# A change to a kernel

A Trainium2 kernel in raw Bass. Each change is traced through the code before it is run; then its result is given, and at the end why.

## The inputs

From the reference program:

~~~python
kernel_name = 'mk_prb_d1_jaxref_r8_866db7'
~~~

The reference program's inputs, by name, type and shape:

~~~text
L0_attn_x: float32 [8, 512, 128]
L0_attn_w_qkv: float32 [128, 3072]
L0_attn_w_out: float32 [1024, 128]
L0_attn_b_out: float32 [128]
L0_attn_logit_scale: float32 [16, 1, 1]
L0_ffn_Wqkv: float32 [6, 128, 3072]
L0_ffn_q_scale: float32 [6, 64]
L0_ffn_k_scale: float32 [6, 64]
L0_ffn_Wo: float32 [6, 1024, 128]
L0_ffn_ln_g: float32 [6, 128]
L0_ffn_ln_b: float32 [6, 128]
L0_ffn_W1: float32 [6, 128, 682]
L0_ffn_b1: float32 [6, 682]
L0_ffn_W2: float32 [6, 341, 128]
L0_ffn_b2: float32 [6, 128]
~~~

## The kernel

This version passes the check below. Parts that the changes do not touch are left out, as marked.

~~~python
from contextlib import ExitStack
import numpy as np
import concourse.bass as bass
from concourse import mybir
P = 128
ALU = mybir.AluOpType
ACT = mybir.ActivationFunctionType
F32 = mybir.dt.float32
I32 = mybir.dt.int32
BF16 = mybir.dt.bfloat16
X = mybir.AxisListType.X
DIM = 128
H, DH = 16, 64
PAIRS = H // 2
INNER = H * DH
WIN = 32
KEYS = 2 * WIN
CST = 3 * 128 + KEYS
SEQ = 512
NU = SEQ // P
NW = P // WIN
QK_SCALE = 8.0
MAX_LOG_SCALE = float(np.log(1.0 / 0.01))
NORM_FLOOR = 1e-24
EPS = 1e-5
FH = int(DIM * 4 * 2 / 3)
CH = [P, P, FH - 2 * P]
NC = len(CH)
ONES_ROW = 96
NEG = -1e30
ROOT_CONSTS = (3.0, 12.0, 768.0)
ROOT_SCALE = 8192.0
RS = 11
RS_POOL = 12
STEPS = PAIRS * NU
NB_ = 8
FOLD = {(0, 3): 0, (1, 0): 1, (1, 2): 2, (1, 3): 3}
class Turn:
    def __init__(self, l, b, c, v, first=False, last=False):
        self.l, self.b, self.c, self.v, self.first, self.last = l, b, c, v, first, last
        self.static = isinstance(b, int)
        self.t = l * (NB_ * NU) + b * NU + c
        self.f1, self.f2 = l * NB_ + b - 1, l * NB_ + b - 2
        self.ahead = v if not self.static or b < NB_ - 1 else 1 - v
    def has(self, k):
        if not self.static:
            return True
        n = self.b * NU + self.c + k
        return (not self.first or n >= 0) and (not self.last or n < NB_ * NU)
    def ffn(self, d):
        if not self.static:
            return True
        return (not self.first or self.b >= d) and (not self.last or self.b - d < NB_)
    def first_batch(self):
        return self.static and self.b == 0
    def finishes(self):
        return self.last and not (self.static and self.b < 2)
    def turn_of(self, b, c):
        return self.static and self.b == b and self.c == c
    def batch(self, d):
        return (self.b + d) % NB_ if self.static else self.b + d
def build(nc, x_in, consts, a_logit, a_bout, a_wqk, a_wv, a_wo, l_wqk, l_wv, l_wo, l_scale, l_w1, l_w2, l_small, out, xd, accd, vd):
    NB = x_in.shape[0]
    L = l_w1.shape[0]
    NBLK = NB * NU
    assert NB == NB_ and L % 2 == 0
    x_dram = x_in.rearrange("b (k p) d -> p (b k) d", p=P)
    out_dram = out.rearrange("b (k p) d -> b p k d", p=P)
    with ExitStack() as ctx:
        def sb(name, shape, dt=F32):
            return ctx.enter_context(nc.sbuf_tensor(name, shape, dt))
        credits = {}
        def sem(name, credit=0):
            s = ctx.enter_context(nc.semaphore(name))
            credits[name] = (s, credit)
            return s
        def at(name, n):
            return n + credits[name][1]
        x = sb("x", [P, NBLK * DIM])
        acc = sb("acc", [P, NBLK * DIM])
# ... lines 81 to 87 left out
        sq = sb("sq", [P, 2 * INNER])
# ... lines 89 to 96 left out
        wm = sb("wm", [P, 4 * INNER])
        wv = sb("wv", [P, PAIRS, DIM])
        wo = sb("wo", [P, PAIRS, DIM])
        cst = sb("cst", [P, CST])
        tab = sb("tab", [P, 2, NU, 2, DH])
# ... lines 102 to 110 left out
        rt = sb("rt", [P, 2 * H])
# ... lines 112 to 114 left out
        sc = sb("sc", [P, H])
        boutb = sb("boutb", [P, DIM])
        st = sb("st", [P, NU, 6])
        agg = sb("agg", [P, NU, 2])
        mv = sb("mv", [P, NBLK, 2])
        av = sb("av", [P, NBLK])
        rstd = sb("rstd", [P, NBLK])
        artmp = sb("artmp", [P, NBLK])
        ass = sb("ass", [P, NU * 4])
        arn = sb("arn", [P, NU * 4])
        art = sb("art", [P, NU * 4])
# ... lines 126 to 128 left out
        fhalf = sb("fhalf", [P, NU])
        frn = sb("frn", [P, NU])
        frt = sb("frt", [P, NU])
        xsh = sb("xsh", [P, NU, DIM])
# ... lines 133 to 137 left out
        fh = sb("fh", [P, NC, SEQ])
# ... lines 139 to 141 left out
        wqkL = (wm[:, 0:2 * INNER], acc[:, 0:2 * INNER])
        mhL = tuple(a[:, 2 * INNER:4 * INNER].rearrange("p (h d) -> p h d", h=H) for a in (wm, acc))
        wqkA = wqkL[0].rearrange("p (a c) -> p a c", a=PAIRS)
        eA = t12[:].rearrange("p (j s k) -> p j s k", j=NU, s=2)
        pTA = kpad[:].rearrange("p h c -> p (h c)")[:, 0:4 * NU * SEQ].rearrange("p (v s k q) -> p v s k q", v=2, s=2, k=SEQ // WIN)
        qkA = qn[:].rearrange("p (v u c) -> p v u c", v=2, u=NU)
        qTA, kTA = (qk[:].rearrange("p (i v c) -> p i v c", i=2, v=2)[:, i] for i in range(2))
# ... lines 149 to 151 left out
        ones = pT[:].rearrange("p n h q -> p (n h q)")[:, SEQ:2 * SEQ]
        rdenA = pT[:].rearrange("p n h q -> p (n h q)")[:, 0:SEQ]
        rB = pn[:, SEQ:2 * SEQ]
        vrep = (y[:], wm[:, 2 * INNER:4 * INNER].rearrange("p (k d) -> p k d", k=SEQ // WIN))
        oTA = es[:].rearrange("p (v c) -> p v c", v=2)
        xnn = pn[:, 0:SEQ]
        fnt = xnT[:]
        fg = qk[:, 0:SEQ]
        fxn = qk[:, 3 * SEQ:4 * SEQ]
        ps = ctx.enter_context(nc.psum_tensor("ps", [P, 8 * 512], F32))
        def bank(n, w=1):
            return ps[:, 512 * n:512 * (n + w)]
        pool0, pool1, pool2, pool3 = bank(0, 2), bank(2, 2), bank(4, 2), bank(6, 2)
        ps_x = bank(1)
        ps_q, ps_k, ps_v, ps_w = bank(4), bank(5), bank(6), bank(7)
        ps_heads = bank(4, 4).rearrange("p (g c) -> p g c", g=NW)
        ps_o = ps[:, 0:DIM]
        s_ld = sem("s_ld")
        s_wa = sem("s_wa")
        s_wq = sem("s_wq")
        s_wvo = sem("s_wvo")
        s_w1 = sem("s_w1")
        s_w2 = sem("s_w2")
        s_xd = sem("s_xd")
        s_accd = sem("s_accd")
        s_accr = sem("s_accr")
        s_wqs = sem("s_wqs")
        s_avg = sem("s_avg")
        s_mask = sem("s_mask")
        s_row = sem("s_row")
        s_zero = sem("s_zero")
        s_sc = sem("s_sc")
        s_m = sem("s_m")
        s_msb = sem("s_msb")
        s_tab = sem("s_tab")
        s_rs = sem("s_rs")
        l_fl = sem("l_fl")
        l_gs = sem("l_gs")
        l_rs = sem("l_rs")
        a_st = sem("a_st")
        a_mv = sem("a_mv")
        a_mvc = sem("a_mvc", 1)
        a_xn = sem("a_xn")
        a_xcp = sem("a_xcp", 1)
        a_xt = sem("a_xt")
# ... lines 197 to 206 left out
        a_dev = sem("a_dev")
# ... lines 208 to 217 left out
        a_e = sem("a_e")
# ... lines 219 to 223 left out
        a_y = sem("a_y")
# ... lines 225 to 262 left out
        f_zero = sem("f_zero")
# ... lines 264 to 280 left out
        def keys(odd, u):
            rows = slice(odd * DH, (odd + 1) * DH)
            return (kpad[rows].rearrange("p (a s) c -> p a s c", s=2)[:, :, odd, WIN + u * P:WIN + (u + 1) * P],
                    pool2[rows].rearrange("p (h c) -> p h c", h=PAIRS))
        def layers(eng, turn):
            def layer(l, v, first=False, last=False):
                for b in range(-1 if first else 0, 2):
                    for c in range(NU):
                        turn(Turn(l, b, c, v, first, last))
                with eng.Fori(2, NB - 1) as b:
                    for c in range(NU):
                        turn(Turn(l, b, c, v, first, last))
                for b in range(NB - 1, NB + 2 if last else NB):
                    for c in range(NU):
                        turn(Turn(l, b, c, v, first, last))
            layer(0, 0, first=True)
            with eng.Fori(0, L // 2 - 1) as pair:
                layer(pair * 2 + 1, 1)
                layer(pair * 2 + 2, 0)
            layer(L - 1, 1, last=True)
        def periods(b, first, last):
            for a in range(-2 if first else 0, PAIRS + 2 if last else PAIRS):
                yield a, b * PAIRS + a, lambda d, a=a: (not first or a + d >= 0) and (not last or a + d < PAIRS)
        def all_batches(eng, attend):
            attend(0, True, False)
            with eng.Fori(1, NB - 1) as b:
                attend(b, False, False)
            attend(NB - 1, False, True)
        def past(eng, s, n):
            if not (isinstance(n, int) and n <= 0):
                eng.wait_ge(s, n)
        def fold_part(s):
            if s.static and s.b == -1:
                return 0, 0, s.c
            if s.static and not s.last and (s.b, s.c) in FOLD:
                return s.l + 1, 1 - s.v, FOLD[s.b, s.c]
            return None
        def slot(h):
            return h % 2 * PAIRS + h // 2
        def heads(ap, n):
            return ap.rearrange("p (h d) -> p h d", h=n)
        def newton(pool, done, count, root, half, tmp, steps=range(RS_POOL), scaled=False):
            for step in steps:
                const = root_const[:, step // 4] if scaled else c15[:, 0:root.shape[-1]]
                to, a, b, op = ((tmp, root, root, ALU.mult), (tmp, tmp, half, ALU.mult),
                                (tmp, const, tmp, ALU.subtract), (root, root, tmp, ALU.mult))[step % 4]
                if step:
                    pool.wait_ge(done, count * RS_POOL + step)
                nc.gpsimd.tensor_tensor(to, a, b, op).then_inc(done, 1)
        def rsqrt(src, dst, tmp, calls, pre, const):
            steps = [0]
            def link(ins):
                steps[0] += 1
                ins.then_inc(s_rs, 1)
                if steps[0] < RS:
                    nc.vector.wait_ge(s_rs, calls * RS + steps[0])
            link(nc.vector.tensor_scalar(src[1], src[0], const, None, pre))
            v = src[1]
            link(nc.vector.tensor_scalar(dst.bitcast(I32), v.bitcast(I32), -0.5, float(0x5F3759DF), ALU.mult, ALU.add))
            for _ in range(3):
                link(nc.vector.scalar_tensor_tensor(out=tmp, in0=dst, scalar=-0.5, in1=dst, op0=ALU.mult, op1=ALU.mult))
                link(nc.vector.tensor_tensor(tmp, tmp, v, ALU.mult))
                link(nc.vector.scalar_tensor_tensor(out=dst, in0=tmp, scalar=1.5, in1=dst, op0=ALU.add, op1=ALU.mult))
        block = ctx.enter_context(nc.Block())
        @block.sync
        def _(sp):
            for s, credit in credits.values():
                if credit:
                    sp.sem_inc(s, credit)
            sp.dma_start(cst[:], consts[:, 0:CST]).then_inc(s_ld, 16)
            sp.dma_start(sc[:], a_logit.partition_broadcast(P)).then_inc(s_ld, 16)
            sp.dma_start(boutb[:], a_bout.partition_broadcast(P)).then_inc(s_ld, 16)
            sp.dma_start(tab[:].rearrange("p a b c d -> p (a b c d)"), consts[:, CST:]).then_inc(s_ld, 16)
            for b in range(NB):
                sp.dma_start(acc[:, b * SEQ:(b + 1) * SEQ].rearrange("p (k d) -> p k d", k=NU),
                             x_dram[:, b * NU:(b + 1) * NU, :]).then_inc(s_ld, 16)
            def layer_row(ap, l):
                return ap[bass.ds(l, 1)].rearrange("a p n -> (a p) n")
            def layer_projection(l, v):
                sp.dma_start(wqkL[v], layer_row(l_wqk, l)).then_inc(s_wq, 16)
            def layer_value_output(l):
                sp.dma_start(wv[:].rearrange("p h d -> p (h d)"), layer_row(l_wv, l)).then_inc(s_wvo, 16)
                sp.dma_start(wo[:].rearrange("p h d -> p (h d)"), layer_row(l_wo, l)).then_inc(s_wvo, 16)
            def layer_scales(l):
                sp.dma_start(qks[:].rearrange("p a d -> p (a d)"),
                             l_scale[bass.ds(l, 1)].rearrange("a n -> (a n)").partition_broadcast(P)).then_inc(s_wqs, 16)
            def layer_up(l):
                sp.dma_start(w1[:], layer_row(l_w1, l)).then_inc(s_w1, 16)
                sp.dma_start(sm[:], layer_row(l_small, l)).then_inc(s_w1, 16)
            def layer_down(l):
                sp.dma_start(w2[:].rearrange("p c d -> p (c d)"), layer_row(l_w2, l)).then_inc(s_w2, 16)
            def store_tokens(b):
                rows = x[:, bass.ds(b * SEQ, SEQ)].rearrange("p (k d) -> p k d", k=NU)
                to = xd[bass.ds(b, 1)].rearrange("a n d -> (a n) d")
                sp.dma_start(to[WIN:WIN + SEQ, 0:DH].rearrange("(k p) d -> p k d", p=P), rows[:, :, 0:DH]).then_inc(s_xd, 16)
                sp.dma_start(to[WIN + 1:WIN + SEQ + 1, DH:DIM].rearrange("(k p) d -> p k d", p=P),
                             rows[:, :, DH:DIM]).then_inc(s_xd, 16)
            sp.dma_start(wqkL[0], a_wqk).then_inc(s_wa, 16)
            sp.dma_start(wv[:].rearrange("p h d -> p (h d)"), a_wv).then_inc(s_wa, 16)
            sp.dma_start(wo[:].rearrange("p h d -> p (h d)"), a_wo).then_inc(s_wa, 16)
            layer_up(0)
            layer_down(0)
            layer_scales(0)
# ... lines 384 to 387 left out
            def store_sums(b):
                to, rows = accd[:, bass.ds(b * SEQ, SEQ)], acc[:, bass.ds(b * SEQ, SEQ)]
                sp.wait_ge(a_acc, (b + 1) * PAIRS)
                sp.dma_start(to, rows).then_inc(s_accd, 16)
# ... lines 392 to 414 left out
            sp.wait_ge(s_xd, 64 * NB)
            sp.wait_ge(f_zero, 1)
            def turn(s):
                c, t = s.c, s.t
                if s.turn_of(-1, 2):
                    store_sums(NB - 1)
                    layer_value_output(0)
                    sp.wait_ge(s_accd, 16 * NB)
                if s.has(4):
                    past(sp, l_y, t + 1)
                    rows = xd[bass.ds(s.batch(1), 1)].rearrange("a n d -> (a n) d")
                    sp.dma_start(xs[:, c], rows[WIN + c * P:WIN + (c + 1) * P]).then_inc(l_xs[c], 16)
                if c == 2 and s.ffn(2) and not s.finishes():
                    sp.wait_ge(s_xd, 32 * (2 * NB + s.f2 + 1))
                if s.has(3):
                    u = (c + 3) % NU
                    rows = xd[bass.ds(s.batch(c > 0), 1)].rearrange("a n d -> (a n) d")
                    sp.dma_start(xw[:, u], rows[u * P:(u + 1) * P]).then_inc(l_xw[u], 16)
                if s.turn_of(0, 0) and not s.last:
                    sp.wait_ge(s_m, (s.l + 1) * NU)
                    layer_value_output(s.l + 1)
                if s.turn_of(0, 3) and not s.last:
                    past(sp, l_pk, s.l * NBLK)
                    layer_projection(s.l + 1, 1 - s.v)
                    sp.wait_ge(s_tab, s.l + 1)
                    layer_scales(s.l + 1)
                if s.turn_of(1, 2) and not s.first:
                    sp.wait_ge(f_o, s.l * NB)
                    layer_down(s.l)
                if s.turn_of(1, 2) and s.last:
                    sp.wait_ge(l_o, s.l * NBLK)
                    sp.dma_start(wm[:], accd[:]).then_inc(s_accr, 16)
                if s.turn_of(NB - 1, 0) and not s.last:
# ... lines 448 to 468 left out
        def _(pool):
# ... lines 470 to 476 left out
            def copy_batch(b):
                pool.wait_ge(a_xn, b + 1)
                nc.gpsimd.tensor_copy(x[:, bass.ds(b * SEQ, SEQ)], xnn).then_inc(a_xcp, 1)
            def attend(b, first, last):
                for a, i, has in periods(b, first, last):
# ... lines 482 to 488 left out
                    if has(2):
# ... lines 490 to 497 left out
                        root = arn[:].rearrange("p (u c) -> p u c", u=NU)[:, :, 0:2]
                        pool.wait_ge(a_rs, (n + 1) * RS_POOL)
                        nc.gpsimd.tensor_tensor(root, root, sc[:, 2 * c:2 * c + 2].unsqueeze(1).to_broadcast([P, NU, 2]),
                                                ALU.mult).then_inc(a_sr, 1)
                        pool.wait_ge(a_sr, n + 1)
                        nc.gpsimd.tensor_tensor(heads(groups, NU * 4), heads(groups, NU * 4),
                                                arn[:].unsqueeze(2).to_broadcast([P, NU * 4, DH]), ALU.mult).then_inc(a_kn, 1)
                    if a == 5 and not last:
                        copy_batch(b + 1)
            copy_batch(0)
            all_batches(pool, attend)
            pool.wait_ge(a_acc, NB * PAIRS)
            nc.gpsimd.memset(kpad[:], 0.0).then_inc(s_zero, 1)
            def turn(s):
# ... lines 512 to 525 left out
                if c == 0 and s.ffn(1):
# ... lines 527 to 532 left out
                    pool.wait_ge(f_dv, n + 1)
                    pool.wait_ge(f_rs, (n + 1) * RS_POOL)
                    nc.gpsimd.tensor_tensor(heads(fnt, NU), heads(fnt, NU), frn[:].unsqueeze(2).to_broadcast([P, NU, DIM]),
                                            ALU.mult).then_inc(f_xn, 1)
            layers(pool, turn)
        @block.scalar
        def _(act):
            act.wait_ge(s_ld, 16 * (4 + NB))
            act.activation(mask[:], cst[:, P:P + KEYS].unsqueeze(1).to_broadcast([P, H // 2, KEYS]),
                           ACT.Copy).then_inc(s_mask, 1)
            act.activation(msel[:].rearrange("p a q -> p (a q)"), cst[:, P + KEYS:CST], ACT.Copy).then_inc(s_mask, 1)
            act.wait_ge(s_sc, 1)
            act.activation(sc[:], sc[:], ACT.Exp).then_inc(s_sc, 1)
            act.wait_ge(s_sc, 2)
            act.activation(sc[:], sc[:], ACT.Copy, scale=-1.0).then_inc(s_sc, 1)
            def copy_tokens(b):
                act.wait_ge(a_xt, b + 1)
                act.activation(xnT[:], ps_w, ACT.Copy).then_inc(a_xtsb, 1)
            def exponentials(a, n, j):
                t = n * NU + j
                act.wait_ge(a_mx, t + 1)
                past(act, a_T, t - 3)
                for h in range(2):
                    e = act.activation(eA[:, j, h], bank(j % 2 * 2 + h), ACT.Exp, bias=amx[:, j, h:h + 1], scale=-1.0,
                                       accum_out=aden[:, a % 2, j, h:h + 1])
                e.then_inc(a_e, 1)
            def attend(b, first, last):
                for a, i, has in periods(b, first, last):
# ... lines 561 to 578 left out
                    if has(1):
                        act.wait_ge(a_tq, i + 2)
                        act.activation(qTA[:, (a + 1) % 2], ps_q, ACT.Copy).then_inc(a_qT, 1)
                        act.wait_ge(a_tk, i + 2)
                        act.activation(kTA[:, (a + 1) % 2], ps_k, ACT.Copy).then_inc(a_kT, 1)
                    if has(-1):
                        n = i - 1
                        act.wait_ge(a_rb, n + 1)
                        past(act, a_ysb, n)
                        act.activation(rB, ps_v, ACT.Copy).then_inc(a_rB, 1)
                    if has(0):
                        exponentials(a, i, 1)
# ... lines 591 to 593 left out
            def copy_y(half, src):
                return act.activation(y[:].rearrange("p h (w q) -> p w h q", w=NW)[:, 2 * half:2 * half + 2],
                                      src.rearrange("p (w h q) -> p w h q", w=2, h=H), ACT.Copy)
            def gelu(n, c, layer):
                if c == 0:
                    act.wait_ge(f_bs, layer)
                act.wait_ge(f_u, n * NC + (c + 1))
                past(act, f_h, n * NC + c)
                act.activation(fg[0:CH[c], :], bank(7)[0:CH[c], :], ACT.Gelu,
                               bias=b1s[0:CH[c], NC + c:NC + c + 1]).then_inc(f_g, 1)
# ... lines 604 to 647 left out
            layers(act, turn)
        @block.vector
        def _(dve):
            dve.wait_ge(s_ld, 16 * (4 + NB))
            nc.vector.tensor_scalar(sc[:], sc[:], MAX_LOG_SCALE, None, ALU.min).then_inc(s_sc, 1)
            nc.vector.memset(xsh[0:1, 0, DH:DIM], 0.0).then_inc(f_zero, 1)
            nc.vector.memset(fh[DH:P, NC - 1], 0.0).then_inc(s_row, 1)
            dve.wait_ge(s_row, 1)
            nc.vector.memset(fh[ONES_ROW:ONES_ROW + 1, NC - 1], 1.0).then_inc(s_row, 1)
            dve.wait_ge(s_sc, 3)
            with dve.Fori(0, NB) as b:
                for u in range(NU):
                    if u == 0:
                        dve.wait_ge(a_mvc, at("a_mvc", b))
                    stat = nc.vector.bn_stats(st[:, u], acc[:, bass.ds(b * SEQ + u * P, P)])
                stat.then_inc(a_st, 1)
                dve.wait_ge(a_st, b + 1)
                nc.vector.memset(rt[:, 0:NU], 0.0)
                for u in range(NU):
                    stat = nc.vector.bn_aggr(agg[:, u], st[:, u])
                stat.then_inc(a_mv, 1)
                dve.wait_ge(a_mv, at("a_mv", b + 1))
                nc.vector.tensor_copy(mv[:, bass.ds(b * NU, NU)], agg[:]).then_inc(a_mvc, 1)
            dve.wait_ge(a_mvc, at("a_mvc", NB))
            rsqrt((mv[:, :, 1], av[:]), rstd[:], artmp[:], 0, ALU.add, EPS)
            dve.wait_ge(s_rs, RS)
            def normalize_tokens(b):
                tokens = acc[:, bass.ds(b * SEQ, SEQ)]
                dve.wait_ge(a_xcp, at("a_xcp", b))
                past(dve, a_xt, b)
                nc.vector.tensor_tensor(heads(xnn, NU), heads(tokens, NU),
                                        mv[:, bass.ds(b * NU, NU), 0:1].to_broadcast([P, NU, DIM]), ALU.subtract).then_inc(a_dev, 1)
                dve.wait_ge(a_dev, b + 1)
                nc.vector.tensor_tensor(heads(xnn, NU), heads(xnn, NU),
                                        rstd[:, bass.ds(b * NU, NU)].unsqueeze(2).to_broadcast([P, NU, DIM]),
                                        ALU.mult).then_inc(a_xn, 1)
                nc.vector.tensor_tensor(heads(tokens, NU), heads(tokens, NU), boutb[:].unsqueeze(1).to_broadcast([P, NU, DIM]),
                                        ALU.add).then_inc(a_b, 1)
            def smallest(n, j):
                dve.wait_ge(a_s, n * NU + j + 1)
                nc.vector.tensor_reduce(amx[:, j], bank(j % 2 * 2, 2).rearrange("p (s k) -> p s k", s=2), X,
                                        ALU.min).then_inc(a_mx, 1)
            def transpose_weights(a, n, j):
                dve.wait_ge(a_e, n * NU + j + 1)
                if j == 0:
                    past(dve, a_y, n - 1)
                nc.vector.transpose(pTA[:, a % 2, :, :, j * WIN:(j + 1) * WIN],
                                    eA[:, j].rearrange("p s (k c) -> p s k c", c=WIN)).then_inc(a_T, 1)
            def attend(b, first, last):
                for a, i, has in periods(b, first, last):
# ... lines 698 to 722 left out
                    if has(2):
# ... lines 724 to 730 left out
                        nc.vector.tensor_scalar(arn[:].bitcast(I32), ass[:].bitcast(I32), -0.5,
                                                float(0x5F3759DF - (1 << 22)), ALU.mult, ALU.add).then_inc(a_gs, 1)
                    if has(0):
                        smallest(i, 2)
                        transpose_weights(a, i, 1)
                    if a == 4 and not last:
                        normalize_tokens(b + 1)
                    if has(0):
                        smallest(i, 3)
                        transpose_weights(a, i, 2)
            normalize_tokens(0)
            all_batches(dve, attend)
            def scale_tables(l):
                dve.wait_ge(s_wqs, (l + 1) * 16)
                nc.vector.tensor_tensor(tabl[:, 0].rearrange("p b c d -> p b (c d)"), tab[:, 0].rearrange("p b c d -> p b (c d)"),
                                        qks[:].rearrange("p c d -> p (c d)").unsqueeze(1).to_broadcast([P, NU, 2 * DH]),
                                        ALU.mult)
                for lo, hi in ((0, DH // 2), (DH // 2, 0)):
                    t = nc.vector.tensor_tensor(tabl[:, 1, :, :, lo:lo + DH // 2], tab[:, 1, :, :, lo:lo + DH // 2],
                                                qks[:, :, hi:hi + DH // 2].unsqueeze(1).to_broadcast([P, NU, 2, DH // 2]),
                                                ALU.mult)
                t.then_inc(s_tab, 1)
                dve.wait_ge(s_tab, l + 1)
            def rotate(i, u, src, done):
                half = slice(i * INNER, (i + 1) * INNER)
                q3, t13, t23 = heads(src, H), heads(t1[:, half], H), heads(t2[:, half], H)
                nc.vector.tensor_tensor(t13, q3, tabl[:, 0, u, i].unsqueeze(1).to_broadcast([P, H, DH]), ALU.mult)
                for lo, hi in ((0, DH // 2), (DH // 2, 0)):
                    sine = nc.vector.tensor_tensor(
                        t23[:, :, lo:lo + DH // 2], q3[:, :, hi:hi + DH // 2],
                        tabl[:, 1, u, i, lo:lo + DH // 2].unsqueeze(1).to_broadcast([P, H, DH // 2]), ALU.mult)
                sine.then_inc(done, 1)
            def statistics(n):
                dve.wait_ge(f_ld, (n + 1) * 48)
                for k in range(NU):
                    stat = nc.vector.bn_stats(st[:, k], xsh[:, k])
                stat.then_inc(f_st, 1)
                dve.wait_ge(f_st, n + 1)
                nc.vector.memset(artmp[:, 0:NU], 0.0)
                for k in range(NU):
                    stat = nc.vector.bn_aggr(agg[:, k], st[:, k])
                stat.then_inc(f_mv, 1)
                dve.wait_ge(f_mv, n + 1)
                nc.vector.tensor_scalar(fhalf[:], agg[:, :, 1], EPS, 0.5, ALU.add, ALU.mult).then_inc(f_hv, 1)
                dve.wait_ge(f_hv, n + 1)
                nc.vector.tensor_scalar(frn[:].bitcast(I32), fhalf[:].bitcast(I32), -0.5, float(0x5F3759DF - (1 << 22)),
                                        ALU.mult, ALU.add).then_inc(f_gs, 1)
            def gate(n, c):
                dve.wait_ge(f_g, n * NC + (c + 1))
                if c == 0:
                    past(dve, f_o, n)
                nc.vector.scalar_tensor_tensor(out=fh[0:CH[c], c], in0=bank(6)[0:CH[c], :], scalar=b1s[0:CH[c], c:c + 1],
                                               in1=fg[0:CH[c], :], op0=ALU.add, op1=ALU.mult).then_inc(f_h, 1)
            def ffn_bias(l):
                dve.wait_ge(s_w1, (l + 1) * 32)
                past(dve, f_u, l * NB * NC)
                nc.vector.tensor_scalar(w1s[:], w1[:], sm[:, 0:1], None, ALU.mult).then_inc(f_w, 1)
                dve.wait_ge(f_b, l + 1)
                for half in range(2):
                    c0 = half * NC
                    nc.vector.tensor_tensor(b1s[:, c0:c0 + NC - 1], sm[:, 2 + c0:1 + c0 + NC], ps_x[:, c0:c0 + NC - 1], ALU.add)
                    last = nc.vector.tensor_tensor(b1s[0:CH[-1], c0 + NC - 1:c0 + NC], sm[0:CH[-1], 1 + c0 + NC:2 + c0 + NC],
                                                   ps_x[0:CH[-1], c0 + NC - 1:c0 + NC], ALU.add)
                last.then_inc(f_bs, 1)
                dve.wait_ge(f_bs, l + 1)
            def turn(s):
# ... lines 797 to 850 left out
                if s.has(3):
                    dve.wait_ge(l_rs, (t + 4) * RS_POOL)
                    dve.wait_ge(l_rotq, t + 4)
                    dve.wait_ge(l_rotk, t + 4)
                    past(dve, l_tk, t + 3)
                    nc.vector.tensor_tensor(heads(qn[:], 2 * H), heads(t1, 2 * H),
                                            rn[:].unsqueeze(2).to_broadcast([P, 2 * H, DH]), ALU.mult).then_inc(l_qn, 1)
            scale_tables(0)
            dve.wait_ge(s_avg, 3 + len(ROOT_CONSTS))
            layers(dve, turn)
        @block.tensor
        def _(pe):
            def fold(n, q):
                pe.wait_ge(s_wvo, (n + 1) * 32)
                for h in range(H):
                    to = slot(h)
                    if to // 4 == q:
                        rows = slice(h % 2 * DH, (h % 2 + 1) * DH)
                        m = nc.tensor.matmul(ps_x[:, to % 4 * DIM:(to % 4 + 1) * DIM], wv[rows, h // 2], wo[rows, h // 2],
                                             start=True, stop=True)
                m.then_inc(s_m, 1)
            def project(src, i, v, pool):
                for s in range(2):
                    m = nc.tensor.matmul(pool[:, s * 512:(s + 1) * 512], src,
                                         wqkL[v][:, i * INNER + s * 512:i * INNER + (s + 1) * 512], start=True, stop=True)
                return m
            def transposes(i, pool, src):
                for a in range(PAIRS):
                    t = nc.tensor.transpose(pool[:, a * P:(a + 1) * P], src[:, i * INNER + a * P:i * INNER + (a + 1) * P], ident)
                return t
            pe.wait_ge(s_ld, 16 * (4 + NB))
            pe.wait_ge(s_avg, 1)
            pe.wait_ge(s_mask, 2)
            pe.wait_ge(s_row, 2)
            pe.wait_ge(s_wa, 48)
            def transpose_tokens(b):
                pe.wait_ge(a_xn, b + 1)
                for u in range(NU):
                    t = nc.tensor.transpose(ps_w[:, u * P:(u + 1) * P], xnn[:, u * P:(u + 1) * P], ident)
                t.then_inc(a_xt, 1)
            def scores(a, i, j):
                t = i * NU + j
                if j == 0:
                    pe.wait_ge(a_qT, i + 1)
                    pe.wait_ge(a_kT, i + 1)
                past(pe, a_e, t - 1)
                for h in range(2):
                    rows = slice(h * DH, (h + 1) * DH)
                    m = nc.tensor.matmul(bank(j % 2 * 2 + h), qTA[rows, a % 2, j * P:(j + 1) * P], kTA[rows, a % 2],
                                         start=True, stop=True)
                m.then_inc(a_s, 1)
            def values_times(v, part):
                for k in range(part * 8, part * 8 + 8):
                    for h in range(2):
                        cols = slice(h * DH, (h + 1) * DH)
                        for g in range(NW):
                            rows = slice(g * WIN, (g + 1) * WIN)
                            m = nc.tensor.matmul(ps_heads[cols, g, 0:P], vrep[v][rows, k, cols], pTA[rows, v, h, k],
                                                 start=(k == 0), stop=(k == SEQ // WIN - 1), skip_group_check=True)
                return m
            def has(n0, d):
                return n0 is None or 0 <= n0 + d < NB * PAIRS
# ... lines 913 to 937 left out
            def attend_pair(m2, e, c, n0=None):
                i = m2 * 2 + e
                if has(n0, 1):
                    n = i + 1
                    pe.wait_ge(a_kn, n + 1)
                    for part, src, done in ((0, ps_q, a_tq), (1, ps_k, a_tk)):
# ... lines 944 to 947 left out
                        for u in range(NU):
                            m = nc.tensor.transpose(src[:, u * P:(u + 1) * P], qkA[:, 1 - e, u, part * P:(part + 1) * P], ident)
                        m.then_inc(done, 1)
                if has(n0, -1):
                    pe.wait_ge(a_rx, i)
                    if has(n0, 2):
                        pe.wait_ge(a_vsb, i + 3)
# ... lines 955 to 1002 left out
            def windows_times(u, pools):
                for new in range(2):
                    for w in range(NW):
                        rows = slice(w * WIN, (w + 1) * WIN)
                        m = nc.tensor.matmul(pools[w // 2][:, w % 2 * 512:(w % 2 + 1) * 512], (xs if new else xw)[rows, u],
                                             pT[rows, new].rearrange("p h q -> p (h q)"), start=(new == 0), stop=(new == 1),
                                             skip_group_check=True)
                return m
            def ffn_transpose(n):
                pe.wait_ge(f_xn, n + 1)
                past(pe, f_h, n * NC)
                for k in range(NU):
                    t = nc.tensor.transpose(bank(6)[:, k * P:(k + 1) * P], fnt[:, k * P:(k + 1) * P], ident)
                t.then_inc(f_xt, 1)
            def ffn_up(n, c):
                pe.wait_ge(f_T, n + 1)
                past(pe, f_x, n)
                past(pe, f_h, n * NC + c)
                for half in range(2):
                    m = nc.tensor.matmul(bank(6 + half)[0:CH[c], :],
                                         w1s[:, half * FH + c * P:half * FH + c * P + CH[c]], fxn, start=True, stop=True)
                m.then_inc(f_u, 1)
            def ffn_down(n):
                pe.wait_ge(f_h, (n + 1) * NC)
                for k in range(NU):
                    for c in range(NC):
                        rows = P if c < NC - 1 else ONES_ROW + 1
                        m = nc.tensor.matmul(bank(7)[:, k * DIM:(k + 1) * DIM], fh[0:rows, c, k * P:(k + 1) * P],
                                             w2[0:rows, c], start=(c == 0), stop=(c == NC - 1))
                m.then_inc(f_o, 1)
            def ffn_bias(l):
                pe.wait_ge(s_w1, (l + 1) * 32)
                for half in range(2):
                    for c in range(NC):
                        col = half * NC + c
                        m = nc.tensor.matmul(ps_x[0:CH[c], col:col + 1],
                                             w1[:, half * FH + c * P:half * FH + c * P + CH[c]], sm[:, 1:2], start=True, stop=True)
                m.then_inc(f_b, 1)
# ... lines 1041 to 1148 left out
                        past(pe, l_rk, t + 4)
                        past(pe, l_sqk, t + 4)
                    project(xT[:, c % 2], 1, s.ahead, pool1).then_inc(l_pk, 1)
            layers(pe, turn)
def constants():
    row = np.arange(P) % KEYS
    r = (row % WIN)[:, None]
    key = np.arange(KEYS)[None, :]
    first = (row >= WIN)[:, None]
    inside = (r <= key) & (key <= r + WIN) & (~first | (key >= WIN))
    mask = np.where(inside, 0.0, NEG)
    q = np.arange(P)[None, :]
    mine = q % WIN == r
    selects = [np.where(first, mine & (q < WIN), mine & (q >= WIN)), mine & ~first]
    half = np.arange(0, DH, 2, dtype=np.float32)
    inv_freq = (np.float32(1.0) / np.float32(10000.0) ** (half / np.float32(DH))).astype(np.float32)
    t = np.arange(SEQ, dtype=np.float32)
    freqs = t[:, None] * inv_freq[None, :]
    freqs = np.concatenate([freqs, freqs], -1)
    base = (half + np.float32(0.4 * DH)) / np.float32(1.4 * DH)
    scale = base[None, :] ** ((t - SEQ // 2) / np.float32(WIN // 2))[:, None]
    scale = np.concatenate([scale, scale], -1)
    sign = np.where(np.arange(DH) < DH // 2, -1.0, 1.0)
    cos, sin = np.cos(freqs), np.sin(freqs) * sign
    tables = np.stack([np.stack([cos * scale, cos / scale], 1), np.stack([sin * scale, sin / scale], 1)]) / ROOT_SCALE
    tables = tables.reshape(2, NU, P, 2, DH).transpose(2, 0, 1, 3, 4).reshape(P, -1)
    return np.ascontiguousarray(np.concatenate([np.eye(P), mask] + selects + [tables], 1).astype(np.float32))
def pairs_of_heads(w):
    lead = w.shape[:-2]
    n = w.shape[-1]
    w = w.reshape(*lead, PAIRS, P, n)
    return np.ascontiguousarray(np.moveaxis(w, -3, -2)).reshape(*lead, P, PAIRS * n)
def kernel(**inputs):
# ... lines 1182 to 1186 left out
    L = wqkv.shape[0]
# ... lines 1188 to 1216 left out
    aps = {k: nc.dram_tensor(f"in_{k}", v.shape, F32, kind="ExternalInput").ap() for k, v in arrays.items()}
    out = nc.dram_tensor("out_0_dram", x_in.shape, F32, kind="ExternalOutput").ap()
    xd = nc.dram_tensor("tokens_dram", [x_in.shape[0], WIN + SEQ + WIN, DIM], F32, kind="Internal").ap()
    accd = nc.dram_tensor("sums_dram", [P, x_in.shape[0] * SEQ], F32, kind="Internal").ap()
    vd = nc.dram_tensor("values_dram", [PAIRS, SEQ, DIM], F32, kind="Internal").ap()
# ... lines 1222 to 1225 left out
~~~

## The check

Each version is built for the chip and then run in the instruction-level simulator with its race detector on. The run must end, and the outputs must be finite and agree with the reference within bounds. A version can fail by a data race, a semaphore race, a deadlock, NaN or inf, wrong values, a read of memory that it has not written, or a refusal by the build. The simulator fills memory that was never written with NaN and refuses most reads of bytes that still belong to an earlier tile.

## Change 1, to the kernel above

~~~diff
--- before.py
+++ after.py
@@ -116,10 +116,7 @@
         boutb = sb("boutb", [P, DIM])
         st = sb("st", [P, NU, 6])
         agg = sb("agg", [P, NU, 2])
-        mv = sb("mv", [P, NBLK, 2])
-        av = sb("av", [P, NBLK])
-        rstd = sb("rstd", [P, NBLK])
-        artmp = sb("artmp", [P, NBLK])
+        gap = sb("gap", [P, NU])
         ass = sb("ass", [P, NU * 4])
         arn = sb("arn", [P, NU * 4])
         art = sb("art", [P, NU * 4])
@@ -142,6 +139,7 @@
         wqkL = (wm[:, 0:2 * INNER], acc[:, 0:2 * INNER])
         mhL = tuple(a[:, 2 * INNER:4 * INNER].rearrange("p (h d) -> p h d", h=H) for a in (wm, acc))
         wqkA = wqkL[0].rearrange("p (a c) -> p a c", a=PAIRS)
+        wv0, wo0 = sq[:, INNER:2 * INNER], fh[:, 0:2].rearrange("p c n -> p (c n)")
         eA = t12[:].rearrange("p (j s k) -> p j s k", j=NU, s=2)
         pTA = kpad[:].rearrange("p h c -> p (h c)")[:, 0:4 * NU * SEQ].rearrange("p (v s k q) -> p v s k q", v=2, s=2, k=SEQ // WIN)
         qkA = qn[:].rearrange("p (v u c) -> p v u c", v=2, u=NU)
@@ -152,7 +150,7 @@
         ones = pT[:].rearrange("p n h q -> p (n h q)")[:, SEQ:2 * SEQ]
         rdenA = pT[:].rearrange("p n h q -> p (n h q)")[:, 0:SEQ]
         rB = pn[:, SEQ:2 * SEQ]
-        vrep = (y[:], wm[:, 2 * INNER:4 * INNER].rearrange("p (k d) -> p k d", k=SEQ // WIN))
+        vrep = (wm[:, 2 * INNER:4 * INNER].rearrange("p (k d) -> p k d", k=SEQ // WIN), y[:])
         oTA = es[:].rearrange("p (v c) -> p v c", v=2)
         xnn = pn[:, 0:SEQ]
         fnt = xnT[:]
@@ -167,6 +165,10 @@
         ps_heads = bank(4, 4).rearrange("p (g c) -> p g c", g=NW)
         ps_o = ps[:, 0:DIM]
         s_ld = sem("s_ld")
+        s_x0 = sem("s_x0")
+        s_x = sem("s_x")
+        s_wv0 = sem("s_wv0")
+        s_tb = sem("s_tb")
         s_wa = sem("s_wa")
         s_wq = sem("s_wq")
         s_wvo = sem("s_wvo")
@@ -184,13 +186,14 @@
         s_m = sem("s_m")
         s_msb = sem("s_msb")
         s_tab = sem("s_tab")
-        s_rs = sem("s_rs")
         l_fl = sem("l_fl")
         l_gs = sem("l_gs")
         l_rs = sem("l_rs")
         a_st = sem("a_st")
         a_mv = sem("a_mv")
-        a_mvc = sem("a_mvc", 1)
+        a_hv = sem("a_hv")
+        a_xg = sem("a_xg")
+        a_xr = sem("a_xr")
         a_xn = sem("a_xn")
         a_xcp = sem("a_xcp", 1)
         a_xt = sem("a_xt")
@@ -310,8 +313,6 @@
             if not (isinstance(n, int) and n <= 0):
                 eng.wait_ge(s, n)
         def fold_part(s):
-            if s.static and s.b == -1:
-                return 0, 0, s.c
             if s.static and not s.last and (s.b, s.c) in FOLD:
                 return s.l + 1, 1 - s.v, FOLD[s.b, s.c]
             return None
@@ -327,33 +328,25 @@
                 if step:
                     pool.wait_ge(done, count * RS_POOL + step)
                 nc.gpsimd.tensor_tensor(to, a, b, op).then_inc(done, 1)
-        def rsqrt(src, dst, tmp, calls, pre, const):
-            steps = [0]
-            def link(ins):
-                steps[0] += 1
-                ins.then_inc(s_rs, 1)
-                if steps[0] < RS:
-                    nc.vector.wait_ge(s_rs, calls * RS + steps[0])
-            link(nc.vector.tensor_scalar(src[1], src[0], const, None, pre))
-            v = src[1]
-            link(nc.vector.tensor_scalar(dst.bitcast(I32), v.bitcast(I32), -0.5, float(0x5F3759DF), ALU.mult, ALU.add))
-            for _ in range(3):
-                link(nc.vector.scalar_tensor_tensor(out=tmp, in0=dst, scalar=-0.5, in1=dst, op0=ALU.mult, op1=ALU.mult))
-                link(nc.vector.tensor_tensor(tmp, tmp, v, ALU.mult))
-                link(nc.vector.scalar_tensor_tensor(out=dst, in0=tmp, scalar=1.5, in1=dst, op0=ALU.add, op1=ALU.mult))
         block = ctx.enter_context(nc.Block())
         @block.sync
         def _(sp):
             for s, credit in credits.values():
                 if credit:
                     sp.sem_inc(s, credit)
+            def load_tokens(b, done):
+                sp.dma_start(acc[:, b * SEQ:(b + 1) * SEQ].rearrange("p (k d) -> p k d", k=NU),
+                             x_dram[:, b * NU:(b + 1) * NU, :]).then_inc(done, 16)
+            load_tokens(0, s_x0)
             sp.dma_start(cst[:], consts[:, 0:CST]).then_inc(s_ld, 16)
+            sp.dma_start(wqkL[0], a_wqk).then_inc(s_wa, 16)
+            sp.dma_start(wv[:].rearrange("p h d -> p (h d)"), a_wv).then_inc(s_wa, 16)
+            sp.dma_start(boutb[:], a_bout.partition_broadcast(P)).then_inc(s_ld, 16)
             sp.dma_start(sc[:], a_logit.partition_broadcast(P)).then_inc(s_ld, 16)
-            sp.dma_start(boutb[:], a_bout.partition_broadcast(P)).then_inc(s_ld, 16)
-            sp.dma_start(tab[:].rearrange("p a b c d -> p (a b c d)"), consts[:, CST:]).then_inc(s_ld, 16)
-            for b in range(NB):
-                sp.dma_start(acc[:, b * SEQ:(b + 1) * SEQ].rearrange("p (k d) -> p k d", k=NU),
-                             x_dram[:, b * NU:(b + 1) * NU, :]).then_inc(s_ld, 16)
+            sp.dma_start(wo[:].rearrange("p h d -> p (h d)"), a_wo).then_inc(s_wa, 16)
+            for b in range(1, NB):
+                load_tokens(b, s_x)
+            sp.dma_start(tab[:].rearrange("p a b c d -> p (a b c d)"), consts[:, CST:]).then_inc(s_tb, 16)
             def layer_row(ap, l):
                 return ap[bass.ds(l, 1)].rearrange("a p n -> (a p) n")
             def layer_projection(l, v):
@@ -375,9 +368,8 @@
                 sp.dma_start(to[WIN:WIN + SEQ, 0:DH].rearrange("(k p) d -> p k d", p=P), rows[:, :, 0:DH]).then_inc(s_xd, 16)
                 sp.dma_start(to[WIN + 1:WIN + SEQ + 1, DH:DIM].rearrange("(k p) d -> p k d", p=P),
                              rows[:, :, DH:DIM]).then_inc(s_xd, 16)
-            sp.dma_start(wqkL[0], a_wqk).then_inc(s_wa, 16)
-            sp.dma_start(wv[:].rearrange("p h d -> p (h d)"), a_wv).then_inc(s_wa, 16)
-            sp.dma_start(wo[:].rearrange("p h d -> p (h d)"), a_wo).then_inc(s_wa, 16)
+            sp.dma_start(wv0, l_wv[0]).then_inc(s_wv0, 16)
+            sp.dma_start(wo0, l_wo[0]).then_inc(s_wv0, 16)
             layer_up(0)
             layer_down(0)
             layer_scales(0)
@@ -418,8 +410,6 @@
                 c, t = s.c, s.t
                 if s.turn_of(-1, 2):
                     store_sums(NB - 1)
-                    layer_value_output(0)
-                    sp.wait_ge(s_accd, 16 * NB)
                 if s.has(4):
                     past(sp, l_y, t + 1)
                     rows = xd[bass.ds(s.batch(1), 1)].rearrange("a n d -> (a n) d")
@@ -435,6 +425,8 @@
                     layer_value_output(s.l + 1)
                 if s.turn_of(0, 3) and not s.last:
                     past(sp, l_pk, s.l * NBLK)
+                    if s.first:
+                        sp.wait_ge(s_accd, 16 * NB)
                     layer_projection(s.l + 1, 1 - s.v)
                     sp.wait_ge(s_tab, s.l + 1)
                     layer_scales(s.l + 1)
@@ -502,8 +494,13 @@
                         pool.wait_ge(a_sr, n + 1)
                         nc.gpsimd.tensor_tensor(heads(groups, NU * 4), heads(groups, NU * 4),
                                                 arn[:].unsqueeze(2).to_broadcast([P, NU * 4, DH]), ALU.mult).then_inc(a_kn, 1)
+                    if a == 2 and not last:
+                        pool.wait_ge(a_xg, b + 2)
+                        newton(pool, a_xr, b + 1, frn[:], fhalf[:], frt[:])
                     if a == 5 and not last:
                         copy_batch(b + 1)
+            pool.wait_ge(a_xg, 1)
+            newton(pool, a_xr, 0, frn[:], fhalf[:], frt[:])
             copy_batch(0)
             all_batches(pool, attend)
             pool.wait_ge(a_acc, NB * PAIRS)
@@ -537,7 +534,7 @@
             layers(pool, turn)
         @block.scalar
         def _(act):
-            act.wait_ge(s_ld, 16 * (4 + NB))
+            act.wait_ge(s_ld, 16 * 3)
             act.activation(mask[:], cst[:, P:P + KEYS].unsqueeze(1).to_broadcast([P, H // 2, KEYS]),
                            ACT.Copy).then_inc(s_mask, 1)
             act.activation(msel[:].rearrange("p a q -> p (a q)"), cst[:, P + KEYS:CST], ACT.Copy).then_inc(s_mask, 1)
@@ -581,6 +578,11 @@
                         act.activation(qTA[:, (a + 1) % 2], ps_q, ACT.Copy).then_inc(a_qT, 1)
                         act.wait_ge(a_tk, i + 2)
                         act.activation(kTA[:, (a + 1) % 2], ps_k, ACT.Copy).then_inc(a_kT, 1)
+                    if last and a == PAIRS:
+                        for q in range(NU):
+                            act.wait_ge(s_m, q + 1)
+                            act.activation(mhL[0][:, q * 4:(q + 1) * 4].rearrange("p h d -> p (h d)"), bank(q),
+                                           ACT.Copy).then_inc(s_msb, 1)
                     if has(-1):
                         n = i - 1
                         act.wait_ge(a_rb, n + 1)
@@ -648,38 +650,32 @@
             layers(act, turn)
         @block.vector
         def _(dve):
-            dve.wait_ge(s_ld, 16 * (4 + NB))
-            nc.vector.tensor_scalar(sc[:], sc[:], MAX_LOG_SCALE, None, ALU.min).then_inc(s_sc, 1)
-            nc.vector.memset(xsh[0:1, 0, DH:DIM], 0.0).then_inc(f_zero, 1)
-            nc.vector.memset(fh[DH:P, NC - 1], 0.0).then_inc(s_row, 1)
-            dve.wait_ge(s_row, 1)
-            nc.vector.memset(fh[ONES_ROW:ONES_ROW + 1, NC - 1], 1.0).then_inc(s_row, 1)
-            dve.wait_ge(s_sc, 3)
-            with dve.Fori(0, NB) as b:
+            def token_statistics(b):
+                if isinstance(b, int):
+                    dve.wait_ge(s_x0, 16)
                 for u in range(NU):
-                    if u == 0:
-                        dve.wait_ge(a_mvc, at("a_mvc", b))
                     stat = nc.vector.bn_stats(st[:, u], acc[:, bass.ds(b * SEQ + u * P, P)])
                 stat.then_inc(a_st, 1)
                 dve.wait_ge(a_st, b + 1)
-                nc.vector.memset(rt[:, 0:NU], 0.0)
+                nc.vector.memset(gap[:], 0.0)
                 for u in range(NU):
                     stat = nc.vector.bn_aggr(agg[:, u], st[:, u])
                 stat.then_inc(a_mv, 1)
-                dve.wait_ge(a_mv, at("a_mv", b + 1))
-                nc.vector.tensor_copy(mv[:, bass.ds(b * NU, NU)], agg[:]).then_inc(a_mvc, 1)
-            dve.wait_ge(a_mvc, at("a_mvc", NB))
-            rsqrt((mv[:, :, 1], av[:]), rstd[:], artmp[:], 0, ALU.add, EPS)
-            dve.wait_ge(s_rs, RS)
+            def token_guess(b):
+                dve.wait_ge(a_mv, b + 1)
+                nc.vector.tensor_scalar(fhalf[:], agg[:, :, 1], EPS, 0.5, ALU.add, ALU.mult).then_inc(a_hv, 1)
+                dve.wait_ge(a_hv, b + 1)
+                nc.vector.tensor_scalar(frn[:].bitcast(I32), fhalf[:].bitcast(I32), -0.5, float(0x5F3759DF - (1 << 22)),
+                                        ALU.mult, ALU.add).then_inc(a_xg, 1)
             def normalize_tokens(b):
                 tokens = acc[:, bass.ds(b * SEQ, SEQ)]
                 dve.wait_ge(a_xcp, at("a_xcp", b))
                 past(dve, a_xt, b)
-                nc.vector.tensor_tensor(heads(xnn, NU), heads(tokens, NU),
-                                        mv[:, bass.ds(b * NU, NU), 0:1].to_broadcast([P, NU, DIM]), ALU.subtract).then_inc(a_dev, 1)
+                nc.vector.tensor_tensor(heads(xnn, NU), heads(tokens, NU), agg[:, :, 0:1].to_broadcast([P, NU, DIM]),
+                                        ALU.subtract).then_inc(a_dev, 1)
                 dve.wait_ge(a_dev, b + 1)
-                nc.vector.tensor_tensor(heads(xnn, NU), heads(xnn, NU),
-                                        rstd[:, bass.ds(b * NU, NU)].unsqueeze(2).to_broadcast([P, NU, DIM]),
+                dve.wait_ge(a_xr, (b + 1) * RS_POOL)
+                nc.vector.tensor_tensor(heads(xnn, NU), heads(xnn, NU), frn[:].unsqueeze(2).to_broadcast([P, NU, DIM]),
                                         ALU.mult).then_inc(a_xn, 1)
                 nc.vector.tensor_tensor(heads(tokens, NU), heads(tokens, NU), boutb[:].unsqueeze(1).to_broadcast([P, NU, DIM]),
                                         ALU.add).then_inc(a_b, 1)
@@ -735,10 +731,24 @@
                         transpose_weights(a, i, 1)
                     if a == 4 and not last:
                         normalize_tokens(b + 1)
+                    if a == 2 and not last:
+                        token_statistics(b + 1)
                     if has(0):
                         smallest(i, 3)
                         transpose_weights(a, i, 2)
+                    if a == 2 and not last:
+                        token_guess(b + 1)
+            token_statistics(0)
+            token_guess(0)
+            dve.wait_ge(s_ld, 16 * 3)
             normalize_tokens(0)
+            nc.vector.tensor_scalar(sc[:], sc[:], MAX_LOG_SCALE, None, ALU.min).then_inc(s_sc, 1)
+            nc.vector.memset(xsh[0:1, 0, DH:DIM], 0.0).then_inc(f_zero, 1)
+            nc.vector.memset(fh[DH:P, NC - 1], 0.0).then_inc(s_row, 1)
+            dve.wait_ge(s_row, 1)
+            nc.vector.memset(fh[ONES_ROW:ONES_ROW + 1, NC - 1], 1.0).then_inc(s_row, 1)
+            dve.wait_ge(s_sc, 3)
+            dve.wait_ge(s_x, 16 * (NB - 1))
             all_batches(dve, attend)
             def scale_tables(l):
                 dve.wait_ge(s_wqs, (l + 1) * 16)
@@ -766,7 +776,7 @@
                     stat = nc.vector.bn_stats(st[:, k], xsh[:, k])
                 stat.then_inc(f_st, 1)
                 dve.wait_ge(f_st, n + 1)
-                nc.vector.memset(artmp[:, 0:NU], 0.0)
+                nc.vector.memset(gap[:], 0.0)
                 for k in range(NU):
                     stat = nc.vector.bn_aggr(agg[:, k], st[:, k])
                 stat.then_inc(f_mv, 1)
@@ -855,20 +865,27 @@
                     past(dve, l_tk, t + 3)
                     nc.vector.tensor_tensor(heads(qn[:], 2 * H), heads(t1, 2 * H),
                                             rn[:].unsqueeze(2).to_broadcast([P, 2 * H, DH]), ALU.mult).then_inc(l_qn, 1)
+            dve.wait_ge(s_tb, 16)
             scale_tables(0)
             dve.wait_ge(s_avg, 3 + len(ROOT_CONSTS))
             layers(dve, turn)
         @block.tensor
         def _(pe):
-            def fold(n, q):
-                pe.wait_ge(s_wvo, (n + 1) * 32)
+            def products(q, a, b, to_bank):
                 for h in range(H):
                     to = slot(h)
                     if to // 4 == q:
                         rows = slice(h % 2 * DH, (h % 2 + 1) * DH)
-                        m = nc.tensor.matmul(ps_x[:, to % 4 * DIM:(to % 4 + 1) * DIM], wv[rows, h // 2], wo[rows, h // 2],
+                        m = nc.tensor.matmul(to_bank[:, to % 4 * DIM:(to % 4 + 1) * DIM], a[rows, h // 2], b[rows, h // 2],
                                              start=True, stop=True)
                 m.then_inc(s_m, 1)
+            def fold(n, q):
+                pe.wait_ge(s_wvo, n * 32)
+                products(q, wv, wo, ps_x)
+            def fold_first(q):
+                pe.wait_ge(s_wv0, 32)
+                pe.wait_ge(a_e, NB * STEPS - (q < 2))
+                products(q, wv0.rearrange("p (h d) -> p h d", h=PAIRS), wo0.rearrange("p (h d) -> p h d", h=PAIRS), bank(q))
             def project(src, i, v, pool):
                 for s in range(2):
                     m = nc.tensor.matmul(pool[:, s * 512:(s + 1) * 512], src,
@@ -878,10 +895,7 @@
                 for a in range(PAIRS):
                     t = nc.tensor.transpose(pool[:, a * P:(a + 1) * P], src[:, i * INNER + a * P:i * INNER + (a + 1) * P], ident)
                 return t
-            pe.wait_ge(s_ld, 16 * (4 + NB))
-            pe.wait_ge(s_avg, 1)
-            pe.wait_ge(s_mask, 2)
-            pe.wait_ge(s_row, 2)
+            pe.wait_ge(s_ld, 16 * 3)
             pe.wait_ge(s_wa, 48)
             def transpose_tokens(b):
                 pe.wait_ge(a_xn, b + 1)
@@ -948,6 +962,9 @@
                         for u in range(NU):
                             m = nc.tensor.transpose(src[:, u * P:(u + 1) * P], qkA[:, 1 - e, u, part * P:(part + 1) * P], ident)
                         m.then_inc(done, 1)
+                if n0 == NB * PAIRS:
+                    for q in range(NU):
+                        fold_first(q)
                 if has(n0, -1):
                     pe.wait_ge(a_rx, i)
                     if has(n0, 2):
@@ -1149,6 +1166,10 @@
                         past(pe, l_rk, t + 4)
                         past(pe, l_sqk, t + 4)
                     project(xT[:, c % 2], 1, s.ahead, pool1).then_inc(l_pk, 1)
+            pe.wait_ge(s_avg, 1)
+            pe.wait_ge(s_mask, 2)
+            pe.wait_ge(s_row, 2)
+            pe.wait_ge(s_msb, NU)
             layers(pe, turn)
 def constants():
     row = np.arange(P) % KEYS
~~~

### Trace

1. The hunks, in order.
 - `mv`, `av`, `rstd`, `artmp` are replaced by `gap` [P,4], so SBUF use shrinks.
 - New views: `wv0` = `sq` columns 1024..2047, and `wo0` = `fh` chunks 0 and 1.
 - `vrep` halves are swapped: even pairs use upper `wm`, odd pairs use `y`.
 - Semaphores: `s_x0`, `s_x`, `s_wv0`, `s_tb`, `a_hv`, `a_xg`, `a_xr` are added. `s_rs` and `a_mvc` are removed.
 - `fold_part` loses the b=-1 case, and `rsqrt` is removed.
 - Sync: loads are reordered, `wv0`/`wo0` are loaded, `layer_value_output(0)` is removed, and the `s_accd` wait moves from turn (-1,2) to (0,3).
 - Pool: a Newton chain per batch on `frn`, `fhalf`, `frt`.
 - Scalar: its first wait becomes 48, and four copies from banks 0..3 to `mhL[0]` are added.
 - Vector: statistics per batch at a=2, setup moved after `normalize_tokens(0)`, and an `s_tb` wait.
 - Tensor: `fold_first`, the wait `n * 32`, and startup waits moved before `layers`.

2. Load counts. `s_ld` now gets `cst`, `boutb`, `sc`: 3 * 16 = 48, matching the three printed waits. `s_x0` gets 16 and `s_x` gets 7 * 16 = 112, waited as `16 * (NB - 1)`. `s_wa` still gets 48. `tab` is first read in `scale_tables(0)`, behind `dve.wait_ge(s_tab...)`'s new predecessor `dve.wait_ge(s_tb, 16)`. All are exact totals, so no partial DMA count is used.

3. Token statistics. Batch 0: `bn_stats` after `s_x0`, `a_st` = 1, `bn_aggr`, `a_mv` = 1, `fhalf` with `a_hv` = 1, `frn` with `a_xg` = 1. Pool waits `a_xg` 1 and runs 12 steps, so `a_xr` = 12; `normalize_tokens(0)` waits 12. In `attend(0)` at a=2: `a_st`, `a_mv`, `a_hv`, `a_xg` reach 2, Pool waits b+2 = 2, and `a_xr` reaches 24; at a=4 the wait is (1+1)*12 = 24. In a middle trip b=3, Pool waits 5 and `a_xr` ends at 60, as normalize waits. The last preparation is for batch 7: `a_xg` 8, `a_xr` 96. `attend(7)` prepares nothing.

4. Could batch b+1 overwrite `agg`, `fhalf` or `frn` too early? The subtraction's read of `agg` is closed by `a_dev`. Pool's read of `fhalf` is closed by `a_xr` before the last multiply. `frn` is read by the multiply and rewritten later on the same Vector queue, with many cross-engine waits between. `st` is reread only before `a_mv`, which is waited. `frn`, `fhalf`, `frt` serve the FFN only in `layers`. `c15` is filled in lines left out.

5. Can a=2 deadlock? Pool waits `a_xg` after it has issued `a_kn` for this period. Vector reaches `token_guess` through `a_s` and `a_e`, which rest on earlier `a_kn` values. No printed wait turns back to Pool's new chain.

6. Is `sc` ready for Pool? `a_xn` no longer follows `s_sc` 3, but `dve.wait_ge(s_sc, 3)` still stands before `all_batches`, where Vector makes `a_gs`. Pool's `sc` read follows its root chain. The lines joining `a_rs` to `a_gs` are left out.

7. `fold_first`. `l_wv[0]` is 128 by 1024 and so are both views; `fh` chunk 2 alone receives the memsets. `a_e` totals 64*4 = 256. `NB * STEPS` = 8*32 = 256. For q=0,1 the wait is 255, meaning j=2 has left banks 0 and 1; j=3 uses banks 2 and 3, taken only after 256. So PSUM banks are free of score readers. Whether attention uses the upper half of `sq` lies in omitted lines; the printed group is NU*4*DH = 1024 columns wide.

8. Destination `mhL[0]`. It equals the new `vrep[0]`. Pair 62 is even and used it; pair 63 is odd and uses `y`. `fold_first` is issued at n0=64, before the values of pair 63 and after those of pair 62. The Trainium skill's tensor engine page states matmuls complete in program order, so `s_m` covers pair 62's reads. `s_msb` reaches 4, and `pe.wait_ge(s_msb, NU)` covers reuse of banks and the read of `mhL[0]`.

9. Later fold counts. With layer 0 no longer using `s_wvo`, layer 1's two DMAs give 32 and `fold(1)` waits 32. Sync issues them at (0,0) after `s_m` 4 and after `store_sums(7)`, whose `a_acc` wait is 64. Hence `wv` and `wo` are out of attention use.

10. The moved `s_accd` wait. Before, Sync waited 128 at (-1,2), then issued `layer_value_output(1)` at (0,0). Thus `fold(1)`, gated by `s_wvo`, and its Scalar copy into `mhL[1]` followed all stores. Now the order is `store_sums(7)`, `layer_value_output(1)` at (0,0), and only at (0,3) `sp.wait_ge(s_accd, 16 * NB)`. Does that wait still cover `mhL[1]`?

11. `mhL[1]` is `acc` columns 2048..4095, the rows of batches 4 to 7 that `store_sums` reads by DMA. `FOLD[(0,3)]` is part 0 of layer 1, four heads of 128 columns: 2048..2559, exactly batch 4. `s_wvo` = 32 no longer implies `s_accd` = 128. The Sync token loads at (0,3), for four turns ahead, are printed before the new wait in the same turn, so consuming them gives no order either. The new wait directly protects `layer_projection`, which writes columns 0..2047.

12. Does the queue order it? The Trainium skill's DMA page says completion is not FIFO per issuing engine, and only the full semaphore count shows the transfer is over. A store being older than the `wv` load therefore does not close it. Part 3, columns 3584..4095, comes at (1,3), behind token loads issued after the wait, so the newest store is probably covered; parts 0 and 1 are the exposed ones. Whether omitted Sync lines wait on earlier `s_accd` values, or Scalar's omitted turn does, cannot be settled here.

13. Weighing. Counts, banks, statistics and the first fold close on the printed lines. The one printed order that disappears is the store of `acc` for batch 4 before Scalar overwrites it with layer 1's folded weights. In time the store is long done, so values should stay right; a detector that demands a semaphore chain would report it. The forecast is a data race, held with moderate doubt because of the omitted waits.

Verdict before the run: it fails with a data race (chance of passing: 49 in 100).

### Result

The version passed the check. It also gave the right result on a Trainium2 chip.

## Why change 1 passed

A near version failed with a data race:

~~~text
RaceCondition: Single-core race (core 0)
WRITE(wm) without proper synchronization with prior op WRITE(wm) that updates a_vr1 to 2000, but this WRITE only waited on a_vr1 >= 1984. The prior op is SDMA packets on HWDGE queue of SP (qSPDynamicHW) engines 0,1,2,3,4,5,6,7,8,9,10,11,12,13,14,15 (#376 on engine 0).
Prior Instruction I-635 :  SP DMACopy wait:S[a_y]>=62 out=[dt.float32@wm_set+2048:[[4096, 32], [128, 16], [1, 128]]] in=[dt.float32@values_dram_set+458752:[[128, 32], [4096, 16], [1, 128]]] queue=qSPDynamicHW mode=Copy oob_is_err=True cce_op=AluOpType.bypass single_packet=False ant_dge_precooked=True  update:S[a_vr1]+=16
[cut]
~~~

From that version to this one:

~~~diff
--- before.py
+++ after.py
@@ -151,5 +151,5 @@
         rdenA = pT[:].rearrange("p n h q -> p (n h q)")[:, 0:SEQ]
         rB = pn[:, SEQ:2 * SEQ]
-        vrep = (y[:], wm[:, 2 * INNER:4 * INNER].rearrange("p (k d) -> p k d", k=SEQ // WIN))
+        vrep = (wm[:, 2 * INNER:4 * INNER].rearrange("p (k d) -> p k d", k=SEQ // WIN), y[:])
         oTA = es[:].rearrange("p (v c) -> p v c", v=2)
         xnn = pn[:, 0:SEQ]
~~~

The tightest place is `mhL[0]`, the upper half of `wm`. Scalar now fills it at `if last and a == PAIRS:`, while the last pair's values are still needed. The new `vrep` puts even pairs there and odd pair 63 in `y[:]`. PE issues `fold_first` at `n0 == NB * PAIRS`. Pair 62's matmuls that read `wm` come before it, and TensorE matmuls complete in program order. The `s_m` wait therefore covers those reads and the loads that fed them.

The near version put odd pairs in `wm`. Its message names the SP load into `wm_set+2048`, source offset 458752 = 7 * 65536, which is pair 7 of a batch. Each such load covers 32 partitions and adds 16, so four add 64 per pair: 1984 = 31 * 64 covers 31 odd pairs, and 2000 belongs to the 32nd, pair 63. The later writer is cut from the message. It is likely Scalar's first copy into `mhL[0]`, which had no order against that load.

The deciding rule is that a write may reuse a buffer that an SP DMA wrote only after a full-count wait covers that earlier DMA write. It comes from the message and the Trainium skill's DMA page.

The trace in hindsight. The forecast was wrong. Steps 11 to 13 went wrong, while step 10 only described the moved wait correctly and asked the question. Step 12 took "completion is not FIFO per issuing engine" as leaving `store_sums` open. The same passage says that each semaphore increment is a strongly ordered write, landing only after every earlier write from that SDMA engine. Its counterexample is a later DMA on fewer engines.

Here `to, rows = accd[:, ...], acc[:, ...]` and the `wv` and `wo` loads all span 128 partitions, so each uses 16 engines. SP issues the stores first, and `pe.wait_ge(s_wvo, n * 32)` needs the full count for `n` = 1. The `accd` writes have then landed, so the reads of `acc` are over. `fold(1)` and its `s_m` follow. Step 11's claim that `s_wvo` = 32 implies nothing about those stores is therefore false, and so is step 13's claim that the order of the batch 4 store before Scalar's overwrite disappears. No second fault remains in the passing version.

Step 8 found the right place but checked only PE reads, not the DMA load of pair 63, which goes to `wm` in the near version and is what that version trips over.

To carry over. When a semaphore wait is moved past a DMA reuse, check whether a later DMA's full count on the same queue and the same 16 SDMA engines already orders the earlier one. When a buffer of an alternating pair is reused early, check which parity the last trip still loads.
